# A change to a kernel

A Trainium2 kernel in raw Bass. Each change is traced through the code before it is run; then its result is given, and at the end why.

## The inputs

The reference program's inputs, by name, type and shape:

~~~text
x: float32 [8, 128, 256]
fside_S2_0: float32 [128]
ctx_2048: float32 [8, 128, 256]
mask_SxS2_bc0: bool [128, 128]
mask_BxS2_bk0: bool [8, 128]
L0_attn_Wq: float32 [256, 256]
L0_attn_Wk: float32 [256, 256]
L0_attn_Wv: float32 [256, 256]
L0_attn_Wo: float32 [256, 256]
L0_attn_bo: float32 [256]
L0_xattn_k: float32 [16, 256]
L0_ffn_shared_w1: float32 [2, 256, 176]
L0_ffn_shared_b1: float32 [2, 176]
L0_ffn_shared_w2: float32 [2, 176, 256]
L0_ffn_shared_b2: float32 [2, 256]
L0_ffn_routed_w1: float32 [16, 256, 176]
L0_ffn_routed_b1: float32 [16, 176]
L0_ffn_routed_w2: float32 [16, 176, 256]
L0_ffn_routed_b2: float32 [16, 256]
L0_ffn_centroids: float32 [16, 256]
L0_ffn_bias: float32 [16]
L1_attn_Wq: float32 [256, 256]
L1_attn_bq: float32 [256]
L1_attn_Wk: float32 [256, 256]
L1_attn_bk: float32 [256]
L1_attn_Wv: float32 [256, 256]
L1_attn_bv: float32 [256]
L1_attn_Wo: float32 [256, 256]
L1_attn_bo: float32 [256]
L1_xattn_Wq: float32 [256, 256]
L1_xattn_bq: float32 [256]
L1_xattn_Wk: float32 [64, 256]
L1_xattn_bk: float32 [64]
L1_xattn_Wv: float32 [64, 256]
L1_xattn_bv: float32 [64]
L1_xattn_Wo: float32 [256, 256]
L1_xattn_bo: float32 [256]
L1_ffn_router_w: float32 [32, 256]
L1_ffn_e_bias: float32 [32]
L1_ffn_W_gate: float32 [32, 256, 128]
L1_ffn_W_up: float32 [32, 256, 128]
L1_ffn_W_down: float32 [32, 128, 256]
L1_ffn_shared_gate: float32 [256, 256]
L1_ffn_shared_up: float32 [256, 256]
L1_ffn_shared_down: float32 [256, 256]
~~~

## The kernel

This version passes the check below. Parts that the changes do not touch are left out, as marked.

~~~python
from contextlib import ExitStack
import concourse.bass as bass
from concourse import mybir
from concourse.alu_op_type import AluOpType as ALU
ACT = mybir.ActivationFunctionType
AX = mybir.AxisListType
F32 = mybir.dt.float32
BF16 = mybir.dt.bfloat16
F16 = mybir.dt.float16
U8 = mybir.dt.uint8
U16 = mybir.dt.uint16
P = 128
B = 8
D = 256
DC = D // P
T = B * P
EPS = 1e-5
NEG = -1.0e30
FAR = -3.0e38
HF = 512
NH = T // HF
# ... lines 22 to 25 left out
NB0 = -(-F0 // P)
# ... lines 27 to 36 left out
NMASK = B * P + P
def decoder_kernel(nc, A, out):
    ctx = ExitStack()
    with ctx:
        def sb(name, shape, dt=F32):
            return ctx.enter_context(nc.sbuf_tensor(name, shape, dt))
        sems = {}
        def S(name):
            if name not in sems:
                sems[name] = ctx.enter_context(nc.semaphore(name))
            return sems[name]
        X = sb("X", [P, B, D])
        xn = sb("xn", [P, B, D])
        xnT = sb("xnT", [P, DC, T])
        CT = sb("CT", [P, B, D])
        ctxT = sb("ctxT", [P, DC, T])
        wr0 = sb("wr0", [P, 2048])
# ... lines 54 to 59 left out
        before = sb("before", [P, P], BF16)
# ... lines 61 to 72 left out
        mv = sb("mv", [P, B, 2])
        rstd = sb("rstd", [P, B])
        veps = sb("veps", [P, B])
        mhalf = sb("mhalf", [P, 1])
        mx = sb("mx", [P, 4, 8], BF16)
        rec = sb("rec", [P, 2, 8])
        nT = sb("nT", [P, 2, 2 * P])
        negidb = sb("negidb", [P, P], BF16)
# ... lines 81 to 85 left out
        R2 = sb("R2", [P, 16384])
# ... lines 87 to 90 left out
        KSb = R2[:, 8192:12288].bitcast(F16).rearrange("p (g t) -> p g t", g=8)
        VC = R2[:, 12288:12288 + B * 272].rearrange("p (b w) -> p b w", b=B)
# ... lines 93 to 104 stand in the diff
        ub = R2[:, 6144:8192].rearrange("p (b d) -> p b d", b=B)
        wb = R2[:, 12288:14336].rearrange("p (b d) -> p b d", b=B)
# ... lines 107 to 155 left out
        t1 = pb1[:, 256:320]
        t2 = pb1[:, 320:448].rearrange("p (g a) -> p g a", a=2)
# ... lines 158 to 177 left out
        PS = ctx.enter_context(nc.psum_tensor("PS", [P, 8, 512], F32))
        def bank(i, n=512, parts=P):
            return PS[0:parts, i, 0:n]
        qk_scr = [nc.dram_tensor(f"qk_scr{i}", (4, D, T), F16, kind="Internal").ap() for i in range(3)]
        SELF0 = dict(n="a0", LM=LMs, H=16, dv=16, upb=2, wt=0, sc=0.25, qb=0, vb=None, ob=0, KS=KSa)
        SELF1 = dict(n="a1", LM=LMs, H=16, dv=16, upb=2, wt=1, sc=0.25, qb=1, vb=1, ob=2, KS=KSb)
        CROSS = dict(n="ax", LM=LMx, H=32, dv=8, upb=4, wt=0, sc=float(8.0 ** -0.5), qb=2, vb=3, ob=4, KS=KSb)
        ATTENTIONS = [SELF0, SELF1, CROSS]
        def past(c, event):
            total = 0
            for a in ATTENTIONS[:ATTENTIONS.index(c)]:
                units = a["upb"] * B
# ... lines 190 to 196 stand in the diff
        def job_list(c):
            one = [(0, 0), (0, 1), (1, 0)] + ([] if c is CROSS else [(1, 1)])
            return [(half, w, cc) for half in range(NH) for w, cc in one]
        def unit_heads(c, u):
            if c is CROSS:
# ... lines 202 to 204 left out
            return [(8 * (u % 2) + 2 * j + k, 64 * k, 48, 4 * (u % 2) + j) for k in range(2) for j in range(4)]
        def mask_of(c, b):
# ... lines 207 to 213 stand in the diff
        block = ctx.enter_context(nc.Block())
        @block.sync
        def _(sp):
            tot = {}
            def load(dst, src, sem, **kw):
                tot[sem] = tot.get(sem, 0) + 16
                sp.dma_start(dst, src, **kw).then_inc(S(sem), 16)
# ... lines 221 to 227 left out
            def stack(c):
# ... lines 229 to 232 left out
                for half in range(NH):
                    ts = slice(half * HF, (half + 1) * HF)
                    sp.wait_ge(S(f"att_parked{half}"), past(c, "parked") + 64)
                    for tile in range(tiles):
                        for w, parts in ((0, (0, 0, 1)), (1, (2, 3, 2))):
                            for term, part in enumerate(parts):
                                row = pitch * tile + dv * term
                                if w == 1 and c is CROSS:
                                    src = scr[part, 0:64, ts].rearrange("(g d) t -> d g t", g=8)
                                else:
                                    src = scr[part, :, ts].rearrange("(g s d) t -> s d g t", g=8, s=tiles)[tile]
                                dst = (QS, c["KS"])[w]
                                sp.dma_start(dst[row:row + dv, :, ts], src).then_inc(S(f"att_stacked{half}"), 16)
            stack(SELF0)
            sp.wait_ge(S("att_st"), 2 * B)
# ... lines 248 to 251 left out
            sp.wait_ge(S("att_proj"), B)
            load(WTs[0][:, :, :, :], A["wt_ax"], "w_ax")
            stack(SELF1)
            sp.wait_ge(S("att_proj"), 2 * B)
# ... lines 256 to 264 left out
            for b in range(B):
                sp.wait_ge(S("x_updated"), 5 * B + b + 1)
                sp.dma_start(out[:, b, :], X[:, b, :]).then_inc(S("stored"), 16)
            sp.wait_ge(S("stored"), 16 * B)
        @block.gpsimd
        def _(pool):
            chain = [0]
            def link(ins):
                chain[0] += 1
                ins.then_inc(S("pool_chain"), 1)
# ... lines 275 to 292 stand in the diff
                                     pattern=pattern, channel_multiplier=mult))
                return g.affine_select(out=v, in_=v, compare_op=ALU.is_ge, fill=0.0, base=hi,
                                       pattern=[[-s, n] for s, n in pattern], channel_multiplier=-mult)
            link(g.memset(ident[:, :], 0.0))
            g.affine_select(out=ident[:, :], in_=ident[:, :], compare_op=ALU.not_equal, fill=1.0, base=0,
                            pattern=[[-1, P]], channel_multiplier=1).then_inc(S("const"), 1)
            def add_row(c, stage, b):
# ... lines 300 to 327 stand in the diff
            pool.wait_ge(S("const"), 1)
            g.tensor_scalar(negidb[:, :], ident[:, :], -1.0, None, ALU.mult).then_inc(S("const"), 1)
# ... lines 330 to 335 left out
            link(g.memset(onesb[:, :], 1.0))
            g.affine_select(out=before[:, :], in_=onesb[:, :], compare_op=ALU.is_ge, fill=0.0, base=-1,
# ... lines 338 to 344 stand in the diff
                if h >= 2:
                    pool.wait_ge(S("conv_done"), 2 * (h - 1))
                for m in range(DC):
                    v = xnT[:, m, :].rearrange("p (b c) -> p b c", b=B)[:, :, h * CI:(h + 1) * CI]
                    k = ctxT[:, m, :].rearrange("p (b c) -> p b c", b=B)[:, :, h * CI:(h + 1) * CI]
                    g.tensor_tensor(kv[:, h % 2, m, :].rearrange("p (b i j) -> p b i j", b=B, i=CI),
                                    v.unsqueeze(3).broadcast_to([P, B, CI, CI]),
                                    k.unsqueeze(2).broadcast_to([P, B, CI, CI]),
                                    ALU.mult).then_inc(S("kv_ready"), 1)
            for b in range(B):
                pool.wait_ge(S("wb_ready"), b + 1)
                g.tensor_tensor(X[:, b, :], X[:, b, :], wb[:, b, :], ALU.add).then_inc(S("x_skip"), 1)
# ... lines 357 to 363 stand in the diff
                pool.wait_ge(S("x_flat"), B)
                g.tensor_tensor(xn16[:, 1, :, ts], xnT[:, :, ts], xn16[:, 0, :, ts], ALU.subtract).then_inc(S("xn16_lo"), 1)
            for i in range(NH * NB0):
                blk = i % NB0
                m = P if blk < NB0 - 1 else LAST0
                pool.wait_ge(S("w16_hi"), 2 * i + 2)
                g.tensor_tensor(w1s[:, i % 4, 1, :, 0:m], W1[:, :, blk * P:blk * P + m], w1s[:, i % 4, 0, :, 0:m],
                                ALU.subtract).then_inc(S("w16_lo"), 1)
# ... lines 372 to 382 stand in the diff
                pool.wait_ge(S("xs_hi"), b + 1)
                g.tensor_tensor(xs[1][:, b, :], xn[:, b, :], xs[0][:, b, :], ALU.subtract).then_inc(S("xs_lo"), 1)
            for j in range(NH * DC):
                half, ic = divmod(j, DC)
                pool.wait_ge(S("s_up"), j + 1)
                g.tensor_tensor(hs[:, ic, half * HF:(half + 1) * HF], gact[:, j % 2, :], uact[:, j % 2, :],
                                ALU.mult).then_inc(S("hs"), 1)
            for gr in range(NGR):
# ... lines 391 to 393 left out
                g.tensor_tensor(w[:, :, 1, :], EW[:, e:e + 2, :], w[:, :, 0, :], ALU.subtract).then_inc(S("cwB_lo"), 1)
        @block.scalar
        def _(act):
            s = nc.scalar
            chain = [0]
            def link(ins):
# ... lines 400 to 411 stand in the diff
                act.wait_ge(S("att_qk_hi"), past(c, "qk_hi") + (half + 1) * jobs(c) // NH)
                act.wait_ge(S("att_qk"), past(c, "qk") + (half + 1) * jobs(c) // NH)
                for part in range(4):
                    if c is CROSS and part >= 2:
                        act.dma_start(scr[part, 0:64, ts], pair[0:64, part, 0, ts]).then_inc(S(f"att_parked{half}"), 16)
                    else:
                        act.dma_start(scr[part, :, ts].rearrange("(c p) t -> p c t", p=P),
                                      pair[:, part, :, ts]).then_inc(S(f"att_parked{half}"), 16)
# ... lines 420 to 426 stand in the diff
                    act.wait_ge(S("att_qk_ps"), past(c, "qk_ps") + i + 1)
                    s.activation(pair[0:m, 2 * w, cc, half * HF:(half + 1) * HF], bank(i % 4, parts=m), ACT.Identity,
                                 bias=bcol[0:m, c["qb"], 2 * w + cc:2 * w + cc + 1]).then_inc(S("att_qk_hi"), 1)
                    if i == jobs(c) // NH:
                        park(c, 0)
                park(c, 1)
# ... lines 433 to 439 stand in the diff
                        if u >= 4:
                            act.wait_ge(S("att_pv"), past(c, "pv") + u - 3)
                        for k in range(2):
# ... lines 443 to 466 stand in the diff
                s.activation(xn16[:, 0, :, ts], xnT[:, :, ts], ACT.Copy).then_inc(S("xn16_hi"), 1)
            act.wait_ge(S("score0_ps"), 1)
            s.activation(rs0, bank(2, B * NR).rearrange("p (b e) -> p b e", b=B), ACT.Sigmoid).then_inc(S("score0"), 1)
            for b in range(B):
                act.wait_ge(S("g3T_ps"), b + 1)
                link(s.activation(g3T[0:96, b * P:(b + 1) * P], PS[0:96, b % 2, 0:P], ACT.Copy))
                s.activation(g0T[:, b * P:(b + 1) * P], PS[0:NE0, b % 2, P:2 * P], ACT.Copy).then_inc(S("g3T"), 1)
            def block_high(i):
# ... lines 475 to 478 left out
                s.activation(w1s[:, i % 4, 0, :, 0:m], W1[:, :, blk * P:blk * P + m], ACT.Copy).then_inc(S("w16_hi"), 1)
                s.activation(w2s[0:m, i % 4, 0, :], W2[0:m, blk, :], ACT.Copy).then_inc(S("w16_hi"), 1)
# ... lines 481 to 483 left out
            for i in range(NH * NB0):
                blk = i % NB0
                m = P if blk < NB0 - 1 else LAST0
                if i >= 1 and i + 2 < NH * NB0:
# ... lines 488 to 490 left out
                    act.wait_ge(S("hg"), i - 1)
                s.activation(hid[0:m, i % 2, :], bank(i % 2, parts=m), ACT.Relu,
# ... lines 493 to 499 stand in the diff
                s.activation(xs[0][:, b, :], xn[:, b, :], ACT.Copy).then_inc(S("xs_hi"), 1)
            def shared(j):
# ... lines 502 to 504 left out
                s.activation(gact[:, j % 2, :], bank(4 + 2 * (j % 2)), ACT.Silu).then_inc(S("s_gate"), 1)
                s.activation(uact[:, j % 2, :], bank(5 + 2 * (j % 2)), ACT.Copy).then_inc(S("s_up"), 1)
            def high_parts(gr):
# ... lines 508 to 510 left out
                elif gr == 1:
                    act.wait_ge(S("hs"), NH * DC)
# ... lines 513 to 517 left out
                s.activation(EW16[2 * (gr % 3)][:, :, 0, :], EW[:, e:e + 2, :], ACT.Copy).then_inc(S("cwA_hi"), 1)
# ... lines 519 to 523 left out
            for k, (e0, e1) in enumerate(ESPAN):
                for dc in range(DC):
                    s.activation(Xp[:, 0, dc, e0 * CAP:e1 * CAP], bank(2 * k + dc, (e1 - e0) * CAP),
                                 ACT.Copy).then_inc(S("Xp_hi"), 1)
            for gr in range(NGR):
                act.wait_ge(S("eup_ps"), gr + 1)
                s.activation(esig[:, gr % 4, :], bank(gr % 2, GS), ACT.Silu).then_inc(S("esig"), 1)
                for k in ([gr] if gr < NGR - 1 else range(gr, SC)):
                    act.wait_ge(S("PmT_ps"), k + 1)
                    s.activation(PmT[:, k, :], PS[:, 6 + k % 2, :].bitcast(F16), ACT.Copy).then_inc(S("PmT"), 1)
# ... lines 534 to 540 left out
        def _(dve):
            v = nc.vector
            chain = [0]
            def link(ins):
                chain[0] += 1
                ins.then_inc(S("dve_chain"), 1)
                dve.wait_ge(S("dve_chain"), chain[0])
# ... lines 548 to 562 stand in the diff
                if c is SELF0:
                    v.memset(VS[:, :, :, dv:2 * dv], 1.0)
                if cross:
# ... lines 566 to 569 left out
                if cross:
# ... lines 571 to 573 left out
                    v.tensor_scalar(xmask[:, :, :], xmask[:, :, :], NEG, None, ALU.mult).then_inc(S("xmask"), 1)
                for i, (half, w, cc) in enumerate(job_list(c)):
                    m = 64 if cross and w else P
                    ts = slice(half * HF, (half + 1) * HF)
                    dve.wait_ge(S("att_qk_hi"), past(c, "qk_hi") + i + 1)
                    v.scalar_tensor_tensor(pair[0:m, 2 * w + 1, cc, ts], bank(i % 4, parts=m),
                                           bcol[0:m, c["qb"], 2 * w + cc:2 * w + cc + 1],
                                           pair[0:m, 2 * w, cc, ts], ALU.add, ALU.subtract).then_inc(S("att_qk"), 1)
                nkv = 8 if cross else 16
                for b in range(B):
                    dve.wait_ge(S("att_v_ps"), past(c, "v_ps") + b + 1)
# ... lines 585 to 591 left out
                    else:
                        v.tensor_tensor(to, of, bbc[:, c["vb"], 0:nkv * dv].rearrange("p (h e) -> p h e", h=nkv),
                                        ALU.add).then_inc(S("att_v"), 1)
                U = upb * B
                if cross:
# ... lines 597 to 618 stand in the diff
                        r = rec[:, u % 2, :]
                        if cross:
                            gh, rp = divmod(u % 4, 2)
                            o = bank(7, P).rearrange("p (j k e) -> p j k e", j=4, k=2)
                            r = r.rearrange("p (j k) -> p j k", j=4)
                            to = att[:, b % 2, gh * P:(gh + 1) * P].rearrange("p (j r k d) -> p j r k d", j=4, r=2, k=2)[:, :, rp]
                        else:
                            o = bank(7, 2 * P).rearrange("p (k j e) -> p j k e", j=4, k=2)
                            r = r.rearrange("p (j k) -> p j k", j=4)
                            to = att[:, b % 2, u % 2 * P:(u % 2 + 1) * P].rearrange("p (j k d) -> p j k d", j=4, k=2)
                        if u % upb == 0 and b >= 2:
                            dve.wait_ge(S("att_t2"), past(c, "t2") + b - 1)
# ... lines 631 to 642 stand in the diff
            for b in range(B):
                v.scalar_tensor_tensor(ub[:, b, :], xn[:, b, :], skip[:, 0:1], CT[:, b, :], ALU.mult,
                                       ALU.mult).then_inc(S("ub"), 1)
            for b in range(B):
                dve.wait_ge(S("skip_ps"), b + 1)
                v.tensor_tensor(wb[:, b, :], CT[:, b, :], bank(4 + b % 2, 256), ALU.mult).then_inc(S("wb_ready"), 1)
            for h in range(CH):
                for m in range(DC):
# ... lines 651 to 654 left out
                    v.tensor_tensor(z, bank(i % 4).rearrange("p (b i j) -> p b i j", b=B, i=CI),
                                    x1.unsqueeze(3).broadcast_to([P, B, CI, CI]), ALU.mult).then_inc(S("z"), 1)
                    dve.wait_ge(S("z"), i + 1)
                    v.tensor_reduce(oT[:, m, :].rearrange("p (b c) -> p b c", b=B)[:, :, h * CI:(h + 1) * CI],
                                    z.rearrange("p b i j -> p b j i"), AX.X, ALU.add).then_inc(S("oT"), 1)
            for b in range(B):
# ... lines 661 to 666 stand in the diff
            link(v.tensor_tensor(sc0[:, :, 0:NR], rs0, bias0[:, :].unsqueeze(1).broadcast_to([P, B, NR]), ALU.add))
            for b in range(B):
# ... lines 669 to 690 left out
            for i in range(NH * NB0):
# ... lines 692 to 694 left out
                v.tensor_tensor(hg[0:m, i % 2, :], hid[0:m, i % 2, :], bank(2 + i % 2, parts=m),
                                ALU.mult).then_inc(S("hg"), 1)
                if i >= 3:
                    dve.wait_ge(S("down0"), i - 2)
                dve.wait_ge(S("hg"), i + 1)
# ... lines 700 to 705 stand in the diff
                    for t in range(4):
# ... lines 707 to 712 stand in the diff
            link(v.memset(mk1[:, :, E1:36], NEG))
            dve.wait_ge(S("score1"), 1)
            link(v.tensor_tensor(sb1, rs1, ebias[:, :].unsqueeze(1).broadcast_to([P, B, E1]), ALU.add))
            pairs = sb1.rearrange("p b e -> p (b e)").rearrange("p (g a c) -> p g a c", a=2, c=2)
            v.tensor_reduce(big1, pairs, AX.X, ALU.max)
            link(v.tensor_reduce(small1, pairs, AX.X, ALU.min))
# ... lines 719 to 752 left out
            dve.wait_ge(S("att_proj"), 3 * B)
# ... lines 754 to 776 left out
            for k, (e0, e1) in enumerate(ESPAN):
                for dc in range(DC):
                    dve.wait_ge(S("Xp_hi"), DC * k + dc + 1)
                    v.tensor_tensor(Xp[:, 1, dc, e0 * CAP:e1 * CAP], bank(2 * k + dc, (e1 - e0) * CAP),
                                    Xp[:, 0, dc, e0 * CAP:e1 * CAP], ALU.subtract).then_inc(S("Xp_lo"), 1)
            dve.wait_ge(S("slot_of"), 1)
            for hb in range(2):
# ... lines 784 to 789 left out
                v.tensor_reduce(wslot[:, 5 * hb:5 * hb + 5], wprod, AX.XY, ALU.add).then_inc(S("wslot"), 1)
                dve.wait_ge(S("wslot"), hb + 1)
            for gr in range(NGR):
# ... lines 793 to 795 left out
                v.tensor_tensor(eh[:, gr % 2, 1, :], ef[:, gr % 4, :], eh[:, gr % 2, 0, :],
                                ALU.subtract).then_inc(S("eh"), 1)
                if gr >= 1:
                    k = gr - 1
                    dve.wait_ge(S("y_ps"), k + 1)
                    v.tensor_copy(yT[:, :, k * GS:(k + 1) * GS], PS[:, 2 + k % 2, 0:2 * GS].rearrange("p (c s) -> p c s", c=DC)).then_inc(S("yT"), 1)
# ... lines 802 to 805 left out
            v.tensor_copy(yT[:, :, k * GS:(k + 1) * GS], PS[:, 2 + k % 2, 0:2 * GS].rearrange("p (c s) -> p c s", c=DC)).then_inc(S("yT"), 1)
            for k in range(SC):
                dve.wait_ge(S("y_hi"), k + 1)
                v.scalar_tensor_tensor(Y2[:, 1, k, :], bank(4 + k % 4, D), wslot[:, k:k + 1],
                                       Y2[:, 0, k, :], ALU.mult, ALU.subtract).then_inc(S("y_lo"), 1)
            for b in range(B):
                dve.wait_ge(S("e1_out"), b + 1)
                update(b, 5, bank(b % 4, 256))
        @block.tensor
        def _(pe):
            PRODUCTS = ((0, 0), (0, 1), (1, 0))
            def mm(o_, l, r, start, stop):
                return nc.tensor.matmul(o_, l, r, start=start, stop=stop)
# ... lines 819 to 838 stand in the diff
                for i, (half, w, cc) in enumerate(job_list(c)):
                    m = 64 if cross and w else P
                    if i >= 4:
                        pe.wait_ge(S("att_qk"), past(c, "qk") + i - 3)
# ... lines 843 to 846 left out
                for b in range(B):
                    if b >= 2:
                        pe.wait_ge(S("att_v"), past(c, "v") + b - 1)
# ... lines 850 to 854 left out
                def mask(u):
                    b = u // upb
                    if u % (upb * B // NH) == 0:
                        pe.wait_ge(S(f"att_stacked{u // (upb * B // NH)}"), past(c, "stacked") + per_half)
                    m_ = mask_of(c, b)
                    for k in range(2):
                        if u >= 1:
                            pe.wait_ge(S("att_mx"), past(c, "mx") + 2 * u + k - 1)
                        mm(bank(k), identb[:, :], m_.unsqueeze(1).broadcast_to([P, 4, P]), True, False)
                def scores(u):
                    ts = slice(u // upb * P, (u // upb + 1) * P)
                    for j in range(4):
                        for k in range(2):
                            _, row, rows, idx = unit_heads(c, u)[4 * k + j]
                            ins = mm(PS[:, k, j * P:(j + 1) * P], QS[row:row + rows, idx, ts],
                                     c["KS"][row:row + rows, idx, ts], False, j == 3)
                    ins.then_inc(S("att_s"), 1)
# ... lines 872 to 883 stand in the diff
                        for k in range(2):
                            _, row, rows, idx = unit_heads(c, u)[4 * k + j]
                            ins = mm(PS[:, 2 + (2 * u + k) % 3, j * P:(j + 1) * P], c["KS"][row:row + rows, idx, ts],
                                     QS[row:row + rows, idx, ts], False, j == 3)
                    ins.then_inc(S("att_st"), 1)
# ... lines 889 to 896 stand in the diff
                            if cross:
                                w = 16 + 32 * kv_head(c, h) - 16 * k
                                ins = mm(PS[32 * j:32 * j + 32, 5, 0:P], VC[:, b, w:w + 32],
                                         PTm[:, u % 4, 4 * k + j, :], k == 0, k == 1)
                            else:
                                ins = mm(PS[32 * j:32 * j + 32, 5, k * P:(k + 1) * P], VS[:, b, h, :],
                                         PTm[:, u % 4, 4 * k + j, :], True, True)
                    ins.then_inc(S("att_pv"), 1)
                U = upb * B
                pe.wait_ge(S("att_v"), past(c, "v") + B)
# ... lines 907 to 931 stand in the diff
                            pe.wait_ge(S("att_att"), past(c, "att") + u)
# ... lines 933 to 949 stand in the diff
                if b >= 2:
                    pe.wait_ge(S("wb_ready"), b - 1)
                mm(bank(4 + b % 2, 256), chgroup[:, :], ub[:, b, :], True, True).then_inc(S("skip_ps"), 1)
# ... lines 953 to 964 left out
            pe.wait_ge(S("xnT_ready"), 2 * B)
            for b in range(B):
                if b >= 2:
                    pe.wait_ge(S("x_updated"), B + b - 1)
# ... lines 969 to 975 stand in the diff
                    ins = mm(PS[:, 2, b * NR:(b + 1) * NR], xnT[:, dc, b * P:(b + 1) * P], cenT[:, dc, :], dc == 0, dc == 1)
            ins.then_inc(S("score0_ps"), 1)
            pe.wait_ge(S("G3"), 1)
            for b in range(B):
# ... lines 980 to 982 left out
                tr(PS[0:NE0, b % 2, P:2 * P], gf0[:, b, :]).then_inc(S("g3T_ps"), 1)
            pe.wait_ge(S("b_e0"), 16)
            pe.wait_ge(S("sel_ready"), 16)
            pe.wait_ge(S("xn16_lo"), NH)
            pe.wait_ge(S("g3T"), B)
            def up(i):
# ... lines 989 to 1001 left out
                mm(bank(2 + i % 2, parts=m), sel[0:96, blk * P:blk * P + m], g3T[0:96, ts], True, True).then_inc(S("gate_ps"), 1)
            def down(i):
                half, blk = divmod(i, NB0)
                m = P if blk < NB0 - 1 else LAST0
                if blk == 0:
                    for t in range(4):
                        if half:
                            pe.wait_ge(S("x_updated"), 2 * B + t + 1)
# ... lines 1010 to 1020 left out
            for i in range(n0):
                if i + 2 < n0:
                    up(i + 2)
# ... lines 1024 to 1030 stand in the diff
                    ins = mm(PS[:, 2, b * E1:(b + 1) * E1], xnT[:, dc, b * P:(b + 1) * P], rwT[:, dc, :], dc == 0, dc == 1)
            ins.then_inc(S("score1_ps"), 1)
            WT = WTs[1]
            pe.wait_ge(S("w_s1"), 16)
            for j in range(NH * DC):
# ... lines 1036 to 1051 left out
            pe.wait_ge(S("s_up"), NH * DC)
# ... lines 1053 to 1134 left out
def lay_out(a):
# ... lines 1136 to 1176 left out
    masks = np.concatenate([np.broadcast_to(mk.reshape(1, B * P), (P, B * P)), mq], axis=1)
    return dict(
        x=a["x"].transpose(1, 0, 2), ctx=a["ctx_2048"].transpose(1, 0, 2),
        ctxT=a["ctx_2048"].reshape(T, DC, P).transpose(2, 1, 0),
        masks=masks,
# ... lines 1182 to 1204 left out
~~~

## The check

Each version is built for the chip and then run in the instruction-level simulator with its race detector on. The run must end, and the outputs must be finite and agree with the reference within bounds. A version can fail by a data race, a semaphore race, a deadlock, NaN or inf, wrong values, a read of memory that it has not written, or a refusal by the build. The simulator fills memory that was never written with NaN and refuses most reads of bytes that still belong to an earlier tile.

## Change 1, to the kernel above

~~~diff
--- before.py
+++ after.py
@@ -93,12 +93,12 @@
         Toe = R2[:, 8192:12288].rearrange("p (h l) -> p h l", h=CH)
         xmask = R2[:, 14464:14464 + B * P // 2].bitcast(BF16).rearrange("p (b k) -> p b k", b=B)
         att = R2[:, 14976:14976 + 2 * D].rearrange("p (n d) -> p n d", n=2)
-        attT = R2[:, 15488:15488 + D].rearrange("p (c t) -> p c t", c=DC)
-        m8 = R2[:, 15744:15744 + NMASK // 4].bitcast(U8)
+        attT = R2[:, 15488:15488 + 2 * D].rearrange("p (n c t) -> p n c t", n=2, c=DC)
+        m8 = R2[:, 16000:16000 + NMASK // 4].bitcast(U8)
         mk8 = m8[:, 0:B * P].rearrange("p (b k) -> p b k", b=B)
         mq8 = m8[:, B * P:B * P + P]
-        LMs = R2[:, 12288:13312].bitcast(BF16).rearrange("p (n h k) -> p n h k", n=2, h=8)
-        LMx = wr0[:, 0:1024].bitcast(BF16).rearrange("p (n h k) -> p n h k", n=2, h=8)
+        LMs = R2[:, 12288:13824].bitcast(BF16).rearrange("p (n h k) -> p n h k", n=3, h=8)
+        LMx = wr0[:, 0:1536].bitcast(BF16).rearrange("p (n h k) -> p n h k", n=3, h=8)
         kv = R2[:, 0:2048].rearrange("p (n c t) -> p n c t", n=2, c=DC)
         zb = R2[:, 2048:4096].rearrange("p (n t) -> p n t", n=4)
         oT = R2[:, 4096:6144].rearrange("p (c t) -> p c t", c=DC)
@@ -190,7 +190,7 @@
                 total += {"qk_ps": jobs(a), "qk_hi": jobs(a), "qk": jobs(a),
                           "stacked": 16 * 12 * (2 if a is CROSS else 1), "parked": 16 * 4,
                           "s": units, "st": units, "pv": units, "nT": units, "t1": units, "att": units,
-                          "lm": units, "mx": 2 * units, "exp": 2 * units}.get(event, B)
+                          "lm": 2 * units, "mx": 2 * units, "exp": 2 * units}.get(event, B)
             return total
         def jobs(c):
             return NH * (3 if c is CROSS else 4)
@@ -207,7 +207,10 @@
             return xmask[:, b, :] if c is CROSS else causal[:, :]
         def kv_head(c, h):
             return h // 4 if c["n"] == "ax" else h
-        TURN = [0, 2, 4, 0, 0, 0]
+        def turned(stage, b):
+            if stage in (1, 4, 5):
+                return PS[:, 5, 256:512]
+            return bank({0: 0, 2: 4, 3: 0}[stage] + b % 2, 256)
         GE = 4
         NGR = E1 // GE
         GS = GE * CAP
@@ -275,18 +278,11 @@
                 pool.wait_ge(S("pool_chain"), chain[0])
             g = nc.gpsimd
             link(g.memset(mhalf[:, :], -0.5))
-            def rstd_of(stage, b):
-                pool.wait_ge(S("var_ready"), stage * B + b + 1)
-                link(g.tensor_scalar(veps[:, b:b + 1], mv[:, b, 1:2], EPS, None, ALU.add))
-                link(g.tensor_tensor(rstd[:, b:b + 1], veps[:, b:b + 1], mhalf[:, :], ALU.pow))
-                g.tensor_scalar(xn[:, b, :], X[:, b, :], mv[:, b, 0:1], rstd[:, b:b + 1], ALU.subtract,
-                                ALU.mult).then_inc(S("ln_done"), 1)
-            def rstds(stage, then=None, first=0):
-                for b in range(B + 1):
-                    if first <= b < B:
-                        rstd_of(stage, b)
-                    if b >= 1 and then:
-                        then(b - 1)
+            def rstd_of(stage, b, n=1):
+                pool.wait_ge(S("var_ready"), stage * B + b + n)
+                link(g.tensor_scalar(veps[:, b:b + n], mv[:, b:b + n, 1], EPS, None, ALU.add))
+                g.tensor_tensor(rstd[:, b:b + n], veps[:, b:b + n], mhalf[:, :].broadcast_to([P, n]),
+                                ALU.pow).then_inc(S("rstd"), n)
             def band(t, v, lo, hi, pattern, mult=1, fill0=1.0):
                 link(g.memset(v, 1.0))
                 link(g.affine_select(out=v, in_=v, compare_op=ALU.is_ge, fill=0.0, base=lo,
@@ -300,28 +296,31 @@
                 pool.wait_ge(S("rows"), 16)
                 pool.wait_ge(S("ln_done"), stage * B + b + 1)
                 g.tensor_tensor(X[:, b, :], X[:, b, :], bbc[:, c["ob"], :], ALU.add).then_inc(S("x_biased"), 1)
-            def masks(c, next_stage, then=None):
+            def spreads(c, stage, then=None):
                 upb = c["upb"]
                 U = upb * B
                 if c is CROSS:
                     pool.wait_ge(S("xmask"), 1)
                 else:
                     pool.wait_ge(S("const"), 4)
-                for t in range(U + 9):
+                for t in range(U + 14):
                     if t < U:
-                        pool.wait_ge(S("att_mx"), past(c, "mx") + 2 * t + 1)
-                        if t >= 2:
-                            pool.wait_ge(S("att_st"), past(c, "st") + t - 1)
-                        g.tensor_tensor(c["LM"][:, t % 2, 0:4, :],
-                                        mx[:, t % 4, 0:4].unsqueeze(2).broadcast_to([P, 4, P]),
-                                        mask_of(c, t // upb).unsqueeze(1).broadcast_to([P, 4, P]),
-                                        ALU.subtract).then_inc(S("att_lm0"), 1)
-                    u = t - 8
+                        if t >= 3:
+                            pool.wait_ge(S("att_st"), past(c, "st") + t - 2)
+                        for k in range(2):
+                            pool.wait_ge(S("att_mx"), past(c, "mx") + 2 * t + k + 1)
+                            g.tensor_tensor(c["LM"][:, t % 3, 4 * k:4 * k + 4, :],
+                                            mx[:, t % 4, 4 * k:4 * k + 4].unsqueeze(2).broadcast_to([P, 4, P]),
+                                            mask_of(c, t // upb).unsqueeze(1).broadcast_to([P, 4, P]),
+                                            ALU.subtract).then_inc(S("att_lm"), 1)
+                    u = t - 12
                     if 0 <= u < U and u % upb == upb - 1:
-                        rstd_of(next_stage, u // upb)
-                        if then:
-                            then(u // upb)
-            rstds(0, lambda b: add_row(SELF0, 0, b))
+                        rstd_of(stage + 1, u // upb)
+                    u = t - 13
+                    if 0 <= u < U and u % upb == upb - 1 and then:
+                        then(u // upb)
+            for b in range(0, B, 4):
+                rstd_of(0, b, 4)
             link(g.memset(identb[:, :], 0.0))
             g.affine_select(out=identb[:, :], in_=identb[:, :], compare_op=ALU.not_equal, fill=1.0, base=0,
                             pattern=[[-1, P]], channel_multiplier=1).then_inc(S("const"), 1)
@@ -338,7 +337,9 @@
                             pattern=[[1, P]], channel_multiplier=-1).then_inc(S("const"), 1)
             g.iota(slot_iota[:, :], pattern=[[1, CAP]], base=-1000, channel_multiplier=0,
                    allow_small_or_imprecise_dtypes=True).then_inc(S("const"), 1)
-            masks(SELF0, 1)
+            for b in range(B):
+                add_row(SELF0, 0, b)
+            spreads(SELF0, 0)
             pool.wait_ge(S("xnT_ready"), 2 * B)
             pool.wait_ge(S("ctx_loaded"), 32)
             for h in range(CH):
@@ -357,7 +358,10 @@
             def flat(b):
                 pool.wait_ge(S("ln_done"), 2 * B + b + 1)
                 g.tensor_tensor(X[:, b, :], X[:, b, :], xn[:, b, :], ALU.add).then_inc(S("x_flat"), 1)
-            rstds(2, flat)
+            for b in range(0, B, 4):
+                rstd_of(2, b, 4)
+            for b in range(B):
+                flat(b)
             for half in range(NH):
                 pool.wait_ge(S("xn16_hi"), half + 1)
                 ts = slice(half * HF, (half + 1) * HF)
@@ -372,11 +376,12 @@
                 g.tensor_tensor(w2s[0:m, i % 4, 1, :], W2[0:m, blk, :], w2s[0:m, i % 4, 0, :],
                                 ALU.subtract).then_inc(S("w16_lo"), 1)
                 if i == NB0 + 2:
-                    for b in range(B // NH):
-                        rstd_of(3, b)
-            rstds(3, lambda b: add_row(SELF1, 3, b), first=B // NH)
-            masks(SELF1, 4, lambda b: add_row(CROSS, 4, b))
-            masks(CROSS, 5)
+                    rstd_of(3, 0, 4)
+            rstd_of(3, 4, 4)
+            for b in range(B):
+                add_row(SELF1, 3, b)
+            spreads(SELF1, 3, lambda b: add_row(CROSS, 4, b))
+            spreads(CROSS, 4)
             pool.wait_ge(S("att_proj"), 3 * B)
             band(slot_of, slot_of, 0, CAP - 1, [[P, SC], [-CAP, E1]]).then_inc(S("slot_of"), 1)
             for b in range(B):
@@ -400,12 +405,10 @@
                 chain[0] += 1
                 ins.then_inc(S("act_chain"), 1)
                 act.wait_ge(S("act_chain"), chain[0])
-            def xnt(stage):
-                for b in range(B):
-                    act.wait_ge(S("xnT_ps"), stage * B + b + 1)
-                    s.activation(xnT[:, :, b * P:(b + 1) * P],
-                                 bank(TURN[stage] + b % 2, 256).rearrange("p (c t) -> p c t", c=DC),
-                                 ACT.Copy).then_inc(S("xnT_ready"), 1)
+            def xnt(stage, b):
+                act.wait_ge(S("xnT_ps"), stage * B + b + 1)
+                s.activation(xnT[:, :, b * P:(b + 1) * P], turned(stage, b).rearrange("p (c t) -> p c t", c=DC),
+                             ACT.Copy).then_inc(S("xnT_ready"), 1)
             def park(c, half):
                 scr = qk_scr[ATTENTIONS.index(c)]
                 ts = slice(half * HF, (half + 1) * HF)
@@ -420,7 +423,9 @@
             def attention(c, stage):
                 n, H, dv, upb = c["n"], c["H"], c["dv"], c["upb"]
                 cross = n == "ax"
-                xnt(stage)
+                if not cross:
+                    for b in range(B):
+                        xnt(stage, b)
                 act.wait_ge(S("small"), 16)
                 for i, (half, w, cc) in enumerate(job_list(c)):
                     m = 64 if cross and w else P
@@ -433,7 +438,25 @@
                 U = upb * B
                 for half in range(NH):
                     act.wait_ge(S(f"att_parked{half}"), past(c, "parked") + 64)
-                for t in range(U + 7):
+                for t in range(U + 16):
+                    u = t - 5
+                    if 0 <= u < U:
+                        act.wait_ge(S("att_pv"), past(c, "pv") + u + 1)
+                        if u >= 2:
+                            act.wait_ge(S("att_t1"), past(c, "t1") + u - 1)
+                        w = P if cross else 2 * P
+                        s.activation(nT[:, u % 2, 0:w], bank(5, w), ACT.Copy).then_inc(S("att_nT"), 1)
+                    u = t - 9
+                    if 0 <= u < U and u % upb == upb - 1:
+                        b = u // upb
+                        act.wait_ge(S("att_t2"), past(c, "t2") + b + 1)
+                        if b >= 2:
+                            act.wait_ge(S("att_proj"), past(c, "proj") + b - 1)
+                        s.activation(attT[:, b % 2, :, :], bank(6, 256).rearrange("p (c t) -> p c t", c=DC),
+                                     ACT.Copy).then_inc(S("att_attT"), 1)
+                    u = t - 15
+                    if 0 <= u < U and u % upb == upb - 1:
+                        xnt(stage + 1, u // upb)
                     u = t - 2
                     if 0 <= u < U:
                         act.wait_ge(S("att_st"), past(c, "st") + u + 1)
@@ -443,24 +466,12 @@
                             s.activation(PTm[:, u % 4, 4 * k:4 * k + 4, :],
                                          bank(2 + (2 * u + k) % 3).rearrange("p (h q) -> p h q", h=4),
                                          ACT.Exp, scale=c["sc"]).then_inc(S("att_exp"), 1)
-                    u = t - 4
-                    if 0 <= u < U:
-                        act.wait_ge(S("att_pv"), past(c, "pv") + u + 1)
-                        if u >= 2:
-                            act.wait_ge(S("att_t1"), past(c, "t1") + u - 1)
-                        w = P if cross else 2 * P
-                        s.activation(nT[:, u % 2, 0:w], bank(5, w), ACT.Copy).then_inc(S("att_nT"), 1)
-                    u = t - 6
-                    if 0 <= u < U and u % upb == upb - 1:
-                        act.wait_ge(S("att_t2"), past(c, "t2") + u // upb + 1)
-                        s.activation(attT[:, :, :], bank(6, 256).rearrange("p (c t) -> p c t", c=DC),
-                                     ACT.Copy).then_inc(S("att_attT"), 1)
             act.dma_start(WTs[0][:, :, :, :], A["wt_a0"]).then_inc(S("w_a0"), 16)
             act.dma_start(small[:, :], A["small"]).then_inc(S("small"), 16)
             act.dma_start(bbc[:, :, :], A["rows"]).then_inc(S("rows"), 16)
             attention(SELF0, 0)
-            xnt(1)
-            xnt(2)
+            for b in range(B):
+                xnt(2, b)
             for half in range(NH):
                 act.wait_ge(S("xnT_ready"), 2 * B + (half + 1) * B // NH)
                 ts = slice(half * HF, (half + 1) * HF)
@@ -493,7 +504,6 @@
                              bias=b1col[0:m, blk:blk + 1]).then_inc(S("hid"), 1)
             attention(SELF1, 3)
             attention(CROSS, 4)
-            xnt(5)
             act.wait_ge(S("score1_ps"), 1)
             s.activation(rs1, bank(2, B * E1).rearrange("p (b e) -> p b e", b=B), ACT.Sigmoid).then_inc(S("score1"), 1)
             for b in range(B):
@@ -548,15 +558,23 @@
             def variance(b):
                 link(v.bn_stats(stats[:, b, :], X[:, b, :]))
                 v.bn_aggr(mv[:, b, :], stats[:, b, :]).then_inc(S("var_ready"), 1)
-            def update(b, stage, src):
+            def add_to_x(b, src):
                 x = X[:, b, :]
                 v.tensor_tensor(x, x, src, ALU.add).then_inc(S("x_updated"), 1)
+            def update(b, stage, src):
+                add_to_x(b, src)
                 if stage < 5:
                     dve.wait_ge(S("x_updated"), stage * B + b + 1)
                     variance(b)
+            def normalise(stage, b):
+                dve.wait_ge(S("rstd"), stage * B + b + 1)
+                v.tensor_scalar(xn[:, b, :], X[:, b, :], mv[:, b, 0:1], rstd[:, b:b + 1], ALU.subtract,
+                                ALU.mult).then_inc(S("ln_done"), 1)
             for b in range(B):
                 dve.wait_ge(S(f"x_loaded{b}"), 16)
                 variance(b)
+            for b in range(B):
+                normalise(0, b)
             def attention(c, stage):
                 n, H, dv, upb = c["n"], c["H"], c["dv"], c["upb"]
                 cross = n == "ax"
@@ -597,22 +615,8 @@
                     dve.wait_ge(S("xmask"), 1)
                 else:
                     dve.wait_ge(S("const"), 4)
-                for t in range(U + 8):
-                    if t < U:
-                        dve.wait_ge(S("att_s"), past(c, "s") + t + 1)
-                        if t >= 4:
-                            dve.wait_ge(S("att_st"), past(c, "st") + t - 3)
-                        for k in range(2):
-                            v.tensor_reduce(mx[:, t % 4, 4 * k:4 * k + 4], bank(k).rearrange("p (h k) -> p h k", h=4),
-                                            AX.X, ALU.max).then_inc(S("att_mx"), 1)
-                        dve.wait_ge(S("att_mx"), past(c, "mx") + 2 * t + 2)
-                        if t >= 2:
-                            dve.wait_ge(S("att_st"), past(c, "st") + t - 1)
-                        v.tensor_tensor(c["LM"][:, t % 2, 4:8, :],
-                                        mx[:, t % 4, 4:8].unsqueeze(2).broadcast_to([P, 4, P]),
-                                        mask_of(c, t // upb).unsqueeze(1).broadcast_to([P, 4, P]),
-                                        ALU.subtract).then_inc(S("att_lm1"), 1)
-                    u = t - 5
+                for t in range(U + 14):
+                    u = t - 7
                     if 0 <= u < U:
                         b = u // upb
                         dve.wait_ge(S("att_t1"), past(c, "t1") + u + 1)
@@ -631,12 +635,26 @@
                         link(v.reciprocal(r, o[:, :, :, dv]))
                         v.tensor_tensor(to, o[:, :, :, 0:dv], r.unsqueeze(3).broadcast_to([P, 4, 2, dv]),
                                         ALU.mult).then_inc(S("att_att"), 1)
-                    u = t - 7
-                    if 0 <= u < U and u % upb == upb - 1:
+                    u = t - 12
+                    done = 0 <= u < U and u % upb == upb - 1
+                    if done:
                         b = u // upb
                         dve.wait_ge(S("att_proj"), past(c, "proj") + b + 1)
                         dve.wait_ge(S("x_biased"), [0, 0, 0, 1, 2][stage] * B + b + 1)
-                        update(b, stage, PS[:, 6, 256:512])
+                        add_to_x(b, PS[:, 6, 256:512])
+                    if t < U:
+                        dve.wait_ge(S("att_s"), past(c, "s") + t + 1)
+                        if t >= 4:
+                            dve.wait_ge(S("att_lm"), past(c, "lm") + 2 * (t - 3))
+                        for k in range(2):
+                            v.tensor_reduce(mx[:, t % 4, 4 * k:4 * k + 4], bank(k).rearrange("p (h k) -> p h k", h=4),
+                                            AX.X, ALU.max).then_inc(S("att_mx"), 1)
+                    if done:
+                        dve.wait_ge(S("x_updated"), stage * B + b + 1)
+                        variance(b)
+                    u = t - 13
+                    if 0 <= u < U and u % upb == upb - 1:
+                        normalise(stage + 1, u // upb)
             attention(SELF0, 0)
             dve.wait_ge(S("ctx_loaded"), 32)
             dve.wait_ge(S("ln_done"), 2 * B)
@@ -661,6 +679,8 @@
                 dve.wait_ge(S("convT_ps"), b + 1)
                 dve.wait_ge(S("x_skip"), b + 1)
                 update(b, 1, bank(6 + b % 2, 256))
+            for b in range(B):
+                normalise(2, b)
             v.memset(sc0[:, :, NR:20], NEG).then_inc(S("pad0"), 1)
             link(v.memset(G3[:, :, :], 0.0))
             dve.wait_ge(S("score0"), 1)
@@ -700,6 +720,9 @@
                 link(v.tensor_copy(hg16[0:m, i % 3, 0, :], hg[0:m, i % 2, :]))
                 v.tensor_tensor(hg16[0:m, i % 3, 1, :], hg[0:m, i % 2, :], hg16[0:m, i % 3, 0, :],
                                 ALU.subtract).then_inc(S("hg16"), 1)
+                if i == NB0 + 3:
+                    for b in range(4):
+                        normalise(3, b)
                 if i % NB0 == NB0 - 1:
                     half = i // NB0
                     dve.wait_ge(S("down0"), i + 1)
@@ -707,6 +730,8 @@
                         b = 4 * half + t
                         dve.wait_ge(S("x_flat"), b + 1)
                         update(b, 2, bank(4 + t, 256))
+            for b in range(4, B):
+                normalise(3, b)
             attention(SELF1, 3)
             attention(CROSS, 4)
             v.memset(gs1[:, :, NG1:13], NEG)
@@ -819,20 +844,21 @@
             def tr(o_, i_):
                 k = i_.shape[0]
                 return nc.tensor.transpose(o_, i_, ident[0:k, 0:k])
-            def xnt(stage):
-                for b in range(B):
-                    pe.wait_ge(S("ln_done"), stage * B + b + 1)
-                    i = stage * B + b
-                    if b >= 2:
-                        pe.wait_ge(S("xnT_ready"), i - 1)
-                    for cc in range(DC):
-                        ins = tr(PS[:, TURN[stage] + b % 2, cc * P:(cc + 1) * P], xn[:, b, cc * P:(cc + 1) * P])
-                    ins.then_inc(S("xnT_ps"), 1)
+            def xnt(stage, b):
+                i = stage * B + b
+                pe.wait_ge(S("ln_done"), i + 1)
+                if b >= 2:
+                    pe.wait_ge(S("xnT_ready"), i - 1)
+                for cc in range(DC):
+                    ins = tr(turned(stage, b)[:, cc * P:(cc + 1) * P], xn[:, b, cc * P:(cc + 1) * P])
+                ins.then_inc(S("xnT_ps"), 1)
             def attention(c, stage):
                 n, H, dv, upb = c["n"], c["H"], c["dv"], c["upb"]
                 cross = n == "ax"
                 WT = WTs[c["wt"]]
-                xnt(stage)
+                if not cross:
+                    for b in range(B):
+                        xnt(stage, b)
                 pe.wait_ge(S(f"w_{n}"), 16)
                 src = ctxT if cross else xnT
                 pe.wait_ge(S("xnT_ready"), stage * B + B)
@@ -872,12 +898,12 @@
                 def less_max(u):
                     for k in range(2):
                         i = 2 * u + k
-                        pe.wait_ge(S(f"att_lm{k}"), past(c, "lm") + u + 1)
+                        pe.wait_ge(S("att_lm"), past(c, "lm") + i + 1)
                         if i >= 3:
                             pe.wait_ge(S("att_exp"), past(c, "exp") + i - 2)
                         for j in range(4):
                             mm(PS[:, 2 + i % 3, j * P:(j + 1) * P],
-                               c["LM"][:, u % 2, 4 * k + j, :], negidb[:, :], j == 0, False)
+                               c["LM"][:, u % 3, 4 * k + j, :], negidb[:, :], j == 0, False)
                 def scores_by_key(u):
                     ts = slice(u // upb * P, (u // upb + 1) * P)
                     for j in range(4):
@@ -889,8 +915,6 @@
                 def pv(u):
                     b = u // upb
                     pe.wait_ge(S("att_exp"), past(c, "exp") + 2 * u + 2)
-                    if u >= 1:
-                        pe.wait_ge(S("att_nT"), past(c, "nT") + u)
                     for k in range(2):
                         for j in range(4):
                             h = unit_heads(c, u)[4 * k + j][0]
@@ -907,25 +931,25 @@
                 pe.wait_ge(S("const"), 5)
                 if cross:
                     pe.wait_ge(S("xmask"), 1)
-                for t in range(U + 8):
+                projected = turned_x = 0
+                for t in range(U + 15):
+                    if t < U:
+                        mask(t)
+                        scores(t)
                     if 0 <= t - 2 < U:
                         less_max(t - 2)
-                    u = t - 7
+                        scores_by_key(t - 2)
+                    if 5 <= t < U + 5:
+                        pe.wait_ge(S("att_nT"), past(c, "nT") + t - 4)
+                    if turned_x:
+                        pe.wait_ge(S("xnT_ready"), (stage + 1) * B + turned_x)
+                    u = t - 14
                     if 0 <= u < U and u % upb == upb - 1:
-                        pe.wait_ge(S("att_attT"), past(c, "attT") + u // upb + 1)
-                        for cc in range(DC):
-                            ins = mm(PS[:, 6, 256:512], attT[:, cc, :], WT[:, 3, cc, :], cc == 0, cc == 1)
-                        ins.then_inc(S("att_proj"), 1)
+                        xnt(stage + 1, u // upb)
+                        turned_x += 1
+                    if 0 <= t - 4 < U:
+                        pv(t - 4)
                     u = t - 6
-                    if 0 <= u < U and u % upb == upb - 1:
-                        b = u // upb
-                        pe.wait_ge(S("att_att"), past(c, "att") + u + 1)
-                        if b >= 1:
-                            pe.wait_ge(S("x_updated"), stage * B + b)
-                        for cc in range(DC):
-                            ins = tr(PS[:, 6, cc * P:(cc + 1) * P], att[:, b % 2, cc * P:(cc + 1) * P])
-                        ins.then_inc(S("att_t2"), 1)
-                    u = t - 5
                     if 0 <= u < U:
                         pe.wait_ge(S("att_nT"), past(c, "nT") + u + 1)
                         if u >= 1:
@@ -933,17 +957,26 @@
                         for k in range(1 if cross else 2):
                             ins = tr(PS[:, 7, k * P:(k + 1) * P], nT[:, u % 2, k * P:(k + 1) * P])
                         ins.then_inc(S("att_t1"), 1)
-                    if t < U:
-                        mask(t)
-                        scores(t)
-                    if 0 <= t - 2 < U:
-                        scores_by_key(t - 2)
-                    if 0 <= t - 4 < U:
-                        pv(t - 4)
+                    u = t - 8
+                    if 0 <= u < U and u % upb == upb - 1:
+                        b = u // upb
+                        pe.wait_ge(S("att_att"), past(c, "att") + u + 1)
+                        if projected:
+                            pe.wait_ge(S("x_updated"), stage * B + projected)
+                        for cc in range(DC):
+                            ins = tr(PS[:, 6, cc * P:(cc + 1) * P], att[:, b % 2, cc * P:(cc + 1) * P])
+                        ins.then_inc(S("att_t2"), 1)
+                    u = t - 11
+                    if 0 <= u < U and u % upb == upb - 1:
+                        b = u // upb
+                        pe.wait_ge(S("att_attT"), past(c, "attT") + min((t - 7) // upb, B))
+                        for cc in range(DC):
+                            ins = mm(PS[:, 6, 256:512], attT[:, b % 2, cc, :], WT[:, 3, cc, :], cc == 0, cc == 1)
+                        ins.then_inc(S("att_proj"), 1)
+                        projected += 1
             pe.wait_ge(S("const"), 1)
             attention(SELF0, 0)
             pe.wait_ge(S("ctx_loaded"), 32)
-            xnt(1)
             pe.wait_ge(S("const"), 6)
             for b in range(B):
                 pe.wait_ge(S("ub"), b + 1)
@@ -969,7 +1002,8 @@
                 for m in range(DC):
                     ins = tr(PS[:, 6 + b % 2, m * P:(m + 1) * P], oT[:, m, b * P:(b + 1) * P])
                 ins.then_inc(S("convT_ps"), 1)
-            xnt(2)
+            for b in range(B):
+                xnt(2, b)
             pe.wait_ge(S("xnT_ready"), 3 * B)
             for b in range(B):
                 for dc in range(DC):
@@ -1024,7 +1058,6 @@
                 down(i)
             attention(SELF1, 3)
             attention(CROSS, 4)
-            xnt(5)
             pe.wait_ge(S("xnT_ready"), 6 * B)
             for b in range(B):
                 for dc in range(DC):
~~~

### Trace

1. The hunks in order.
- `attT` gets two slots (15488 to 16000), `m8` moves to 16000, and `LMs`/`LMx` get three slots.
- `past` counts `lm` as 2*units.
- `turned` replaces `TURN`; stages 1, 4 and 5 use bank 5 columns 256:512.
- Pool: `rstd_of` is batched and increments the new `rstd` semaphore; `masks` becomes `spreads`.
- ACT: `xnt(stage, b)`; the attention loop is reordered, with nT at t-5, attT at t-9 and xnt at t-15.
- DVE: `normalise` is new; att is at t-7, the update at t-12, normalise at t-13.
- PE: scores_by_key directly follows less_max; t1 is at t-6, t2 at t-8, proj at t-11, xnt at t-14.

2. Space. `m8` has NMASK = 1152 bytes, so 288 words: 16000 to 16288, under 16384. `LMs` needs 3*8*128 bf16 = 3072 elements = 1536 words: 12288 to 13824. VC spans 12288 to 14464 and `xmask` 14464 to 14976, so only VC overlaps, and VC belongs to CROSS, whose masks use `LMx` in `wr0[0:1536]`. `wr0` is 2048 wide; what else uses its columns 1024:1536 is left out. `wb` at 12288:14336 is written by DVE after SELF0's loop, where att_t1 of the last unit follows every score. VC is written by DVE in CROSS after SELF1's last proj. These close.

3. Pool rstd. `mv[:, b:b+n, 1]` is [P, n], and `var_ready` is awaited for b+n. `rstd` rises by n=4 in one increment; waits are `stage*B+b+1`. Stage 0: 4, 8. Stage 1: eight ones. Stage 2: two fours; stage 3: fours. All come from Pool in order, so the totals match. `normalise` reads mv on DVE itself after rstd, which implies var_ready completed. Does `veps` get reused early? The link waits cover veps before pow; the next stage's veps write follows var_ready, which follows normalise and so rstd. Closed.

4. Pool order at stage 0. The constants are written before `add_row(SELF0, 0, b)`, which waits ln_done. DVE normalise(0) waits only rstd. `add_row` writes X[b] after ln_done, hence after normalise has read it. Closed. In stage 1, kv waits xnT_ready 2*B, produced inside SELF0's loop. In stage 3, `rstd_of(3, 0, 4)` at i = NB0+2 waits var_ready 3*B+4; DVE updates blocks 0..3 at i = NB0-1, after down0 ≥ NB0. DVE normalises at i = NB0+3. Pool at NB0+2 needs w16_hi 2*(NB0+2)+2, which ACT emits around i = NB0, and its `rstd_of` waits only for var_ready, which DVE gives at i = NB0-1. No cycle.

5. The spreads loop. At t ≥ 3 it waits att_st t-2, so unit t-3's by-key product is complete before slot t%3 is overwritten. It waits mx 2t+k+1 for half k. less_max(u) waits lm past+2u+k+1; slot u%3 matches. mx slot t%4: DVE waits lm 2*(t-3), so unit t-4's two reads are done. `past(c,"lm")` is 2*units. Closed.

6. PE bank 0/1 mask: mask(u) waits mx 2u+k-1, that is the reduce of unit u-1 in bank k. Closed. Banks 2..4: i%3, with exp i-2 meaning job i-3 evacuated. less_max(u) for k=0,1 at i=2u, 2u+1, needs exp of 2u-2; ACT at t-2 needs st. Fine.

7. Bank 5. pv(u) writes columns 0:256 in iteration t = u+4; ACT copies nT at its iteration u+5. Before pv, PE waits `att_nT ≥ t-4 = u` for t in 5..U+4. At t = 5, u = 1 wants nT ≥ 1. That keeps pv off bank 5 while ACT reads unit u-1. Transposes to bank 5 columns 256:512 happen at t = u+14, after the nT wait and before pv(t-4). At that moment nT ≥ t-4 means all t-4 pv results (units 0..t-5) are copied, so ACT is not reading nT. For t ≥ U+5 no wait applies, but U has been reached. Then ACT reads the turned x in bank 5: PE waits `xnT_ready ≥ (stage+1)*B + turned_x` before the next pv, in the next iteration. But in the same iteration, `xnt` is followed immediately by pv(t-4) writing bank 5 columns 0:256. Can ACT read bank 5's 256:512 for xnT while PE runs pv in the same bank and quadrants? ACT waits only xnT_ps, which fires when the transpose completes.

8. Test it on SELF0, upb = 2, U = 16. u = 1 at t = 15: PE issues xnt(1, 0), xnT_ps rises, then pv(11) waits att_exp 2*11+2 = 24. ACT's xnt is at t = u+15 = 16. Within ACT, iteration 16 does nT(11) first, waiting att_pv ≥ 12, then attT, then xnt. nT(11) waits for pv(11), the very pv issued after that transpose. So ACT's xnt read starts only after pv(11) completed. Then PE's next pv(12) at t = 16 waits xnT_ready ≥ 8+1. That closes it. Past U: u = 15 at t = 29, and pv has ended by t = 19.

9. Deadlock check there. PE at t = 16 waits xnT_ready 9 before t1(10) and pv(12). ACT iteration 16 needs nT(11): pv 12 and att_t1 ≥ 10 (t1(9), PE t = 15); attT at u = 7: att_t2 4, PE t = 15; proj b = 3 waits att_proj ≥ 2: proj u = 3 at PE t = 14. Met. ACT's earlier exps: iteration 15 does exp(13), needing st 14 from PE t = 15. Pv(11) needs exp(11) from ACT 13. Fine. PE t = 16 nT ≥ 12: ACT 16's nT(11), preceding nothing later. xnt(1,0) at PE t = 15 waits ln_done 9: DVE normalise in its iteration 14, after att(7) and reduce(14 runs before it). It needs rstd from Pool t = 13, after lm(13), needing st 11, from PE 12. DVE iteration 14's reduce needs att_s 15: PE t = 14. All earlier.

10. Bank 6. t2(b) writes columns 0:256, attT ACT reads, proj writes 256:512, DVE reads at t-12. t2 at PE t = u+8 runs while DVE may read the proj. `projected` wait: x_updated ≥ stage*B+projected; each proj is thus consumed before the next t2. Proj at t = 12 (u=1) waits attT `min((12-7)//2, 8) = 2`: t2 of u = 1 at t = 9, u = 3 at t = 11; t2 precedes proj in the iteration, so both attT are out and ACT is not reading. Proj at t, u = 3, t = 14: attT 3; t2(u=5) at t = 13. Next t2 at 15 writes after DVE's update wait. Does t2(b=1) at t = 11 overwrite bank 6 before ACT reads b = 0? ACT's attT(0) is at iteration 10, and t2(1) has no attT wait.

11. Test that: t1 at PE t = 11 is unit 5, waiting nT ≥ 6; nT(5) is ACT iteration 10, first statement, before attT(0) in that iteration. Also the t = 11 wait is nT ≥ 7, which is nT(6), ACT iteration 11, after attT(0) was issued in iteration 10. ACT is strict FIFO, and the semaphore fires at completion. So attT(0) is finished. At the tail, t = 21 (u = 13): nT ≤ 16 waits, none for t ≥ 20. t2(u=13) at t = 21: attT(u = 11, ACT 20). The preceding proj at t = 20 (u = 9) waits attT min(13//2, 8) = 6, u = 11 included. t2(15) at t = 23: proj t = 22 waits min(15//2) = 7. Closed.

12. CROSS, upb = 4, U = 32: t2 at 11, 15, 19; proj at 14 waits attT 7//4 = 1; t2(15) has been preceded by nT 11. At 18, 11//4 = 2. Final t2 at 39 with b = 7, prior proj at 38 waits 7. Fine. xnt at t = 17 uses bank 5; pv(13) then ACT 18's nT(13). PE t = 18 waits xnT_ready 41. Fine. CROSS xnt(5) writes xnT; CROSS reads ctxT for K and V, and xnT only in its query products, which stand before the loop. In SELF1's loop xnT(stage 4) is written after its projections finished through att_v and att_qk. Fine.

13. X in the loop. DVE adds, waits x_updated, then variance; Pool's `add_row(CROSS, 4, b)` follows ln_done. It runs at t = u+13, needing DVE's iteration 14 normalise, whose reduce at t = u+13 needs att_s and lm 2*(u+10): Pool has already passed. DVE iteration u+13 does att(u+6) and reduce(u+13), needing an lm count of 2*(u+10). Closed.

14. att: two slots. DVE waits att_t2 b-1 for b ≥ 2. Bank 7: t1 waits att_att u. All match. Tail counts: ACT U+16, PE U+15, DVE U+14, Pool U+14 cover u = U-1.

15. Forecast: a pass. The riskiest access is the turned x sharing bank 5 with pv, closed by ACT's `att_pv` wait before its xnt and PE's `xnT_ready` wait with `turned_x`. Residual risk lies in omitted users of `wr0` and R2.

Verdict before the run: it passes the check (chance of passing: 77 in 100).

### Result

The version failed with a data race.

~~~text
PsumBankConflict: PSUM bank conflict (core 0): PE WRITE(PS) and the earlier DVE READ(PS) both use PSUM bank 6, partitions 0-31, and nothing orders them: the earlier instruction is DVE instruction #130 and engine PE is only synchronized with DVE instructions through #129.
Prior Instruction I-2454 : DVE TensorTensor wait:S[x_biased]>=7 out=[dt.float32@X_set+1536:[[2048, 128], [1, 256]]] in=[dt.float32@X_set+1536:[[2048, 128], [1, 256]], dt.float32@PS_set+3328:[[4096, 128], [1, 256]]] op=AluOpType.add  update:S[x_updated]++1
Current Instruction I-4988 :  PE Matmult wait:S[att_attT]>=8 out=[dt.float32@PS_set+3328:[[4096, 128], [1, 256]]] in=[dt.float32@WT0_set+1536:[[2048, 128], [1, 256]], dt.float32@R2_set+15744:[[16384, 128], [1, 128]]] start_tensor_calc=True stop_tensor_calc=False tile_size=(128, 128) tile_position=(0, 0) 
~~~

## Trying a fix

The earlier side, DVE #130, is `add_to_x` for b = 6 of SELF0 (`x_biased` 7), reading bank 6 columns 256:512. The PE write is the output product of b = 7: `att_attT` 8, and 15744 = 15488 + 256 is slot 1 of `attT`. With `upb` 2 and `U` 16 that product stands at t = 26, the one of b = 6 at t = 24. The only `x_updated` wait precedes `tr` into bank 6; its last use, t = 23, sees `projected` = 6, so block 6's read is never awaited. Moving the product to `t - 11` and the transpose to `t - 8` put two transposes ahead of it. SELF1 has the same tail; CROSS waits for 7 at t = 39. A wait for the previous block's addition at the product itself orders the two, whatever the offsets.

~~~diff
--- before.py
+++ after.py
@@ -971,4 +971,6 @@
                         b = u // upb
                         pe.wait_ge(S("att_attT"), past(c, "attT") + min((t - 7) // upb, B))
+                        if projected:
+                            pe.wait_ge(S("x_updated"), stage * B + projected)
                         for cc in range(DC):
                             ins = mm(PS[:, 6, 256:512], attT[:, b % 2, cc, :], WT[:, 3, cc, :], cc == 0, cc == 1)
~~~

The product of b = 7 now waits for `x_updated` 7 in SELF0 and 31 in SELF1. Earlier products gain nothing new: the transpose three iterations before each already waited for that count. At the tail DVE adds block 6 in its iteration 25, needing only the product of t = 24, so no cycle arises. Bank 5 is guarded past the loop by the `turned_x` wait at t = 30. Left-out users of `wr0` and hidden later races remain the risk. Chance of passing: 85 in 100.

The patched version passed the check.

The pass confirms the `x_updated` wait before the product in the simulator; the patched version was not run on a chip. It cures the fault in SELF0 and SELF1 and gives up no overlap but the racing one. Two forecast claims are false: "three iterations before" holds for CROSS, but in SELF0 the wait already made is one iteration before, at t = 2b+11; and "needing only the product" omits DVE's `x_biased` wait.

## Why change 1 failed

The PSUM page of the Trainium skill gives the rule: accesses by two engines to one bank and quadrant must be ordered. Before the change, the transpose of block 7 waited for the addition of block 6 one iteration before the product of block 7. On a chip the hazard is real: the write hits the very columns being read, and the page states that a collision raises an error and can return wrong data.

The trace in hindsight. Step 10 went wrong: "each proj is thus consumed before the next t2". That protects a projection only where a t2 stands between it and the projection before it, and it was assumed that one always does. Listing both sequences for SELF0 to the end shows t2 ending at 23 and projections at 24 and 26. Step 11 worked through t = 20 to 23, but tested only the `attT` read of columns 0:256 and stopped before 26. Its "none for t ≥ 20" is also false, though harmless: `5 <= t < U + 5` still waits `att_nT` for 16 at t = 20, and t1 waits for it through t = 21.

The kernel before the change had t2 at t-6 and the projection at t-7, so at 21 and 22 for block 7. The change stretched that gap from one iteration to three, and projection 6 fell into it.

CROSS, taken in step 12, was safe before the patch: projection 6, at t = 38, comes before the last t2, at t = 39. Step 15's forecast rested on step 10 and named bank 5 as the riskiest access.

To carry over. When a pipeline change moves a stage to a different offset, check that a wait placed before another stage still falls between each reuse of the bank, including the last trips where that other stage has ended.
